# A change to a kernel

A Trainium2 kernel in raw Bass. Each change is traced through the code before it is run; then its result is given, and at the end why.

## The inputs

From the reference program:

~~~python
kernel_name = 'mk_xattn_ffn_d2_seqx_r8_d917f8'
~~~

The reference program's inputs, by name, type and shape:

~~~text
x: float32 [32, 128, 128]
ctx_1024: float32 [32, 77, 128]
mask_SxS2_bk1: bool [128, 77]
mask_BxS2_bf0: bool [32, 77]
L0_xattn_Wq: float32 [128, 128]
L0_xattn_bq: float32 [128]
L0_xattn_Wk: float32 [128, 128]
L0_xattn_bk: float32 [128]
L0_xattn_Wv: float32 [128, 128]
L0_xattn_bv: float32 [128]
L0_xattn_Wo: float32 [128, 128]
L0_xattn_bo: float32 [128]
L0_ffn_Wg: float32 [8, 128]
L0_ffn_W1: float32 [8, 128, 512]
L0_ffn_W2: float32 [8, 512, 128]
L1_xattn_q_w: float32 [128, 128]
L1_xattn_q_b: float32 [128]
L1_xattn_k_w: float32 [128, 128]
L1_xattn_k_b: float32 [128]
L1_xattn_v_w: float32 [128, 128]
L1_xattn_v_b: float32 [128]
L1_xattn_o_w: float32 [128, 128]
L1_xattn_o_b: float32 [128]
L1_ffn_gate_w: float32 [8, 128]
L1_ffn_gate_b: float32 [8]
L1_ffn_w1: float32 [8, 128, 176]
L1_ffn_b1: float32 [8, 176]
L1_ffn_w3: float32 [8, 128, 176]
L1_ffn_b3: float32 [8, 176]
L1_ffn_w2: float32 [8, 176, 128]
L1_ffn_b2: float32 [8, 128]
L1_ffn_sw1: float32 [128, 176]
L1_ffn_sb1: float32 [176]
L1_ffn_sw3: float32 [128, 176]
L1_ffn_sb3: float32 [176]
L1_ffn_sw2: float32 [176, 128]
L1_ffn_sb2: float32 [128]
~~~

## The kernel

This version passes the check below. Parts that the changes do not touch are left out, as marked.

~~~python
from contextlib import ExitStack
import numpy as np
import concourse.bass as bass
from concourse import mybir
F32 = mybir.dt.float32
BF16 = mybir.dt.bfloat16
U8 = mybir.dt.uint8
U32 = mybir.dt.uint32
ALU = mybir.AluOpType
ACT = mybir.ActivationFunctionType
AX = mybir.AxisListType
B, T, D = 32, 128, 128
TK = 77
H, DH = 16, 8
G, J = 4, 4
# ... lines 16 to 23 left out
E = E0
N = B * T
# ... lines 26 to 28 left out
SLOTS = 2 * N // 128 + E
PAST = SLOTS - 2 * N // 128
REGION = N + 128
SHARED = E * REGION + PAST * 128
RW = 132
C_ID, C_HM, C_BAND, C_COS, C_SIN = 0, 128, 136, 216, 344
C_HALF, C_EPS, C_BEFORE, C_SLOT, C_FIRST = 472, 476, 480, 616, 688
C_END = 704
def shape_constants():
# ... lines 38 to 41 left out
    q, k = np.arange(T)[:, None], np.arange(TK)[None, :]
    c[:, C_BAND:C_BAND + TK] = np.where((k < q - WINDOW) | (k > q), MASKED, 0.0)
    half = DH // 2
    freqs = (np.float32(1.0) / np.float32(10000.0) ** (np.arange(half, dtype=np.float32) / np.float32(half)))
    ang = np.arange(T, dtype=np.float32)[None, :] * freqs.astype(np.float32)[p % half][:, None]
    c[:, C_COS:C_COS + T] = np.cos(ang)
    c[:, C_SIN:C_SIN + T] = np.sin(ang) * np.where(p % DH < half, -1.0, 1.0)[:, None]
    c[:, C_HALF:C_HALF + 4] = -0.5
    c[:, C_EPS:C_EPS + 4] = EPS
    c[:, C_BEFORE:C_BEFORE + 128] = p[:, None] < p[None, :]
# ... lines 52 to 104 stand in the diff
    def __init__(self, sem):
        self.sem, self.n = sem, 0
    def mark(self, ins):
        self.n += 1
        ins.then_inc(self.sem, 1)
    def wait(self, eng):
        eng.wait_ge(self.sem, self.n)
    def then(self, eng, ins):
        self.mark(ins)
# ... lines 114 to 119 stand in the diff
        return ctx.enter_context(nc.sbuf_tensor(f"{name}_{layer}", shape, dt))
    def sem(name):
        return ctx.enter_context(nc.semaphore(f"{name}_{layer}"))
    x, cst, identb = st["x"], st["cst"], st["identb"]
    ident = cst[:, C_ID:C_ID + 128]
# ... lines 125 to 127 left out
    wt = {n: W[:, i, :] for i, n in enumerate(names)}
    bias = {n: cols[:, i:i + 1] for i, n in enumerate(names)}
    bv = sb("bv", [128, 128])
    bo = st["parts"][:, NBE + layer * D:NBE + (layer + 1) * D]
# ... lines 132 to 135 left out
    aT, xT, xrT = turned[:, 0:T], turned[:, T:2 * T], [turned[:, (2 + s) * T:(3 + s) * T] for s in range(2)]
    OTs, rden, an, out_rows = sh["OTs"], sh["rden"], sh["an"], st["out_rows"]
    onesb, beforeb = st["onesb"], st["beforeb"]
    key, topv, topi, picked, oh, both = sh["key"], sh["topv"], sh["topi"], sh["picked"], sh["oh"], sh["both"]
    pos, carry, posk, posf, posi = sh["pos"], sh["carry"], sh["posk"], sh["posf"], sh["posi"]
    swap = sh["swap"]
    if rope:
        yc = swap[:, 0:1024].rearrange("p (j k s d) -> p j k s d", j=2, k=2, s=2)
        qcos, qsin = (swap[:, at:at + 2 * T].rearrange("p (s t) -> p s t", s=2) for at in (1024, 1280))
        lg = swap[:, 1536:1664].rearrange("p (g b e) -> p g b e", g=2, b=8)
# ... lines 146 to 163 left out
    S, ptp, M0, M1 = sh["S"], sh["ptp"], sh["M0"], sh["M1"]
# ... lines 165 to 180 left out
    turned_copied = sem("turned_copied")
# ... lines 182 to 200 left out
    scattered = st["scattered"][layer]
    filled = sem("filled")
    if rope:
        shared_out = [sem(f"shared_out{g}") for g in range(LANES)]
        results_in = [sem(f"results_in{i}") for i in range(2)]
        x_taken = sem("x_taken")
        q_set = sem("q_set")
    else:
        mv_set, counts_ready = sem("mv_set"), sem("counts_ready")
    maps_done = sem("maps_done")
# ... lines 211 to 217 stand in the diff
    def row(n):
        return x[:, n, :]
    def fill_up(eng, experts):
        eng.wait_ge(st["maps_ready"], layer + 1)
        for e in experts:
            count = 128 * (1 if e < E - 1 else 1 + PAST)
            first = nc.s_assert_within(eng.value_load(st["fill"][0:1, e:e + 1]), 0, (e + 1) * REGION - 128,
                                       skip_runtime_bounds_check_because="a region has room for all the tokens")
            eng.dma_start(rows[bass.ds(first, count), :], st["filling"][e * 128:e * 128 + count, :]).then_inc(filled, 16)
# ... lines 227 to 233 left out
    def sync(sp):
        def load_results(j):
            wait(sp, x_taken, j - 1)
            for k in range(2):
                sp.dma_start(yc[:, j % 2, k, :, :], w["results"][k * N:(k + 1) * N, :].rearrange("(b p) d -> p b d", p=128)
# ... lines 239 to 246 stand in the diff
        else:
            sp.dma_start(W[:, :, :], w["W"]).then_inc(consts_in, 16)
            sp.dma_start(cols[:, :], w["cols"]).then_inc(consts_in, 16)
            for at, (b0, b1) in enumerate(((0, 2 * KB), (2 * KB, B))):
                sp.dma_start(ctxT[:, b0 * TK:b1 * TK], st["ctxT_dram"][:, b0 * TK:b1 * TK]).then_inc(ctx_in[at], 16)
# ... lines 252 to 256 left out
            for at, (b0, b1) in enumerate(((2, 8), (8, B))):
                sp.dma_start(x[:, b0:b1, :], st["x_dram"][:, b0:b1, :]).then_inc(st["x_in"][1 + at], 16)
# ... lines 259 to 266 left out
        if rope:
            for k in range(START, LAST):
                if k % 2 and live(k + 9):
                    load_results((k + 9) // 2)
                for n in normed_rows(k):
# ... lines 272 to 285 stand in the diff
        sp.dma_start(W[:, :, :], w["W"]).then_inc(consts_in, 16)
        sp.dma_start(cols[:, :], w["cols"]).then_inc(consts_in, 16)
        sp.dma_start(bv[:, :], w["bv"].partition_broadcast(128)).then_inc(consts_in, 16)
        sp.dma_start(gb[:, :], w["gb"].partition_broadcast(128)).then_inc(consts_in, 16)
    def gpsimd(pool):
        steps = Steps(pool_step)
        zero = st["zero"]
        if not rope:
            nc.gpsimd.memset(mv[:, :, :, :], 1.0).then_inc(mv_set, 1)
            steps.then(pool, nc.gpsimd.memset(vm[:, :, :], 0.0))
# ... lines 296 to 298 left out
            steps.then(pool, last)
            nc.gpsimd.memset(out_rows[:, :, :, :], 0.0).then_inc(mv_set, 1)
# ... lines 301 to 306 left out
        def norms(k):
            t = (k + 4) // 2
            pool.wait_ge(mv_ready, t + 1)
            wait(pool, rstd_ready, t)
            means = mv[:, t % 2, :, 0]
            steps.mark(nc.gpsimd.tensor_tensor(negm[:, :], zero[:, 0:4].bitcast(F32), means, ALU.subtract))
            steps.then(pool, nc.gpsimd.tensor_tensor(vare[:, :], mv[:, t % 2, :, 1], cst[:, C_EPS:C_EPS + 4], ALU.add))
            steps.then(pool, nc.gpsimd.tensor_tensor(rstd[:, t % 2, :], vare[:, :], cst[:, C_HALF:C_HALF + 4], ALU.pow))
            nc.gpsimd.tensor_tensor(nmr[:, t % 2, :], negm[:, :], rstd[:, t % 2, :], ALU.mult).then_inc(rstd_ready, 1)
        def keys(n):
            pool.wait_ge(k_turned, n // KB + 1)
            wait(pool, s_ready, n - 1)
            if not rope:
                pool.wait_ge(masks_set, 1)
                steps.mark(nc.gpsimd.tensor_tensor(
                    bias_qk[:, n % 2, :], negA[:, :], negP[:, n * TK:(n + 1) * TK], ALU.add))
            nc.gpsimd.tensor_tensor(
                kexp[:, n % 2, :, :], kT[:, n * TK:(n + 1) * TK].unsqueeze(1).broadcast_to([128, J, TK]),
                cst[:, C_HM:C_HM + J].unsqueeze(2).broadcast_to([128, J, TK]), ALU.mult).then_inc(kexp_ready, 1)
        def padded_values(n):
            pool.wait_ge(v_copied, n // VB + 1)
            wait(pool, pv_done, n - 1)
            own = vm[:, n % 2, :].rearrange("k (b c) -> k b c", c=VW)
            for i in range(2):
                last = nc.gpsimd.tensor_tensor(
                    own[:, :, 2 * 16 * i:2 * 16 * i + DH],
                    vs[:, n, i * 64:(i + 1) * 64].rearrange("k (b d) -> k b d", d=DH),
                    bv[0:TK, i * 64:(i + 1) * 64].rearrange("k (b d) -> k b d", d=DH), ALU.add)
            last.then_inc(vm_ready, 1)
        def take_results(j):
            pool.wait_ge(results_in[j % 2], 32 * (j // 2) + 32)
            y = [yc[:, j % 2, k, :, :] for k in range(2)]
            steps.then(pool, nc.gpsimd.tensor_tensor(y[0], y[0], y[1], ALU.add))
            xb = x[:, 2 * j:2 * j + 2, :]
            nc.gpsimd.tensor_tensor(xb, xb, y[0], ALU.add).then_inc(x_taken, 1)
        def turn_queries(n):
# ... lines 343 to 371 stand in the diff
                turn_queries(k + 1)
            if live(k + 2):
                keys(k + 2)
            for n in sends.get(k, ()):
                scatter(n)
            yield k
    def k_copy(act, c):
        act.wait_ge(k_ready, c + 1)
        if rope:
            nc.scalar.activation(ks[:, k_chunk(c)], k_banks(c)[1], ACT.Identity, bias=bias["kr"])
        nc.scalar.activation(kT[:, k_chunk(c)], k_banks(c)[0], ACT.Identity, bias=bias["k"]).then_inc(k_copied, 1)
# ... lines 383 to 391 stand in the diff
            else:
                v_copy(act, c)
    def scalar(act):
        def normalised(n):
            j = n // 2
            act.wait_ge(rstd_ready, j + 1)
            if live(n - 2):
                act.wait_ge(turned_ready, n - 4 + 3)
            at = n % 2
            nc.scalar.activation(xn[:, n % 2, :], row(n), ACT.Identity, bias=nmr[:, j % 2, at:at + 1],
                                 scale=rstd[:, j % 2, at:at + 1]).then_inc(xn_ready, 1)
# ... lines 403 to 416 stand in the diff
            more = turned_rows(k)
            first = 0 if live(k - 2) else T if live(k + 2) else 2 * T
            end = (2 + len(more)) * T if more else 2 * T if live(k + 2) else T
            nc.scalar.activation(turned[:, first:end], M1[:, first:end], ACT.Copy).then_inc(turned_copied, 1)
        def exps(n, r):
            act.wait_ge(pt_ready, n * G + (r + 1))
            nc.scalar.activation(pT[:, r, :, :], ptp[r % 2][0:TK, :, :], ACT.Exp, scale=SCALE).then_inc(exp_done, 1)
        def ot_copy(n):
# ... lines 425 to 435 stand in the diff
        if not rope:
            for c in range(KCH):
                k_copy(act, c)
        for k in range(START, LAST):
            a = k - 1
            if live(a):
                exps(a, 0)
# ... lines 443 to 449 stand in the diff
            if not rope and -4 <= k < 0:
                v_copy(act, 2 * k + 8)
                v_copy(act, 2 * k + 9)
            if live(a):
                ot_copy(a)
            if live(k + 4):
                normalised(k + 4)
            for n in normed_rows(k):
                router_rows(n)
# ... lines 459 to 466 stand in the diff
        n = min(B, (c + 1) * KB) - c * KB
        tab = [cst[:, at:at + TK].unsqueeze(1).broadcast_to([128, n, TK]) for at in (C_COS, C_SIN)]
# ... lines 469 to 476 left out
        else:
            turns.wait(dve)
            nc.vector.tensor_tensor(kc, kc, kr, ALU.add).then_inc(k_turned, 1)
    def vector(dve):
        steps = Steps(dve_step)
        V = nc.vector
        dve.wait_ge(st["consts_in"], st["n_consts"])
        def do(ins):
            steps.then(dve, ins)
        def norm_stats(k):
            j, p, t = (k + 4) // 2, (k - 4) // 2, (k + 4) // 2
            of = [(s, 2 * j + s) for s in range(2) if live(2 * j)] + [(2 + s, 2 * p + s) for s in range(2) if live(2 * p)]
            if live(2 * j):
                if rope:
                    dve.wait_ge(x_taken, j + 1)
                else:
                    dve.wait_ge(st["x_in"][0 if j == 0 else 1 if j < 4 else 2], 16)
            if live(2 * p):
                dve.wait_ge(products_taken, k + 2)
            for at, n in of:
                last = V.bn_stats(stats[:, at, :], row(n))
            do(last)
            for at, n in of:
                last = V.bn_aggr(mv[:, t % 2, at, :], stats[:, at, :])
            last.then_inc(mv_ready, 1)
        def over_e(a, size):
            return a.unsqueeze(2).broadcast_to([128, size, E])
# ... lines 504 to 522 stand in the diff
            do(V.reciprocal(rtotal[:, 0:size], total[:, 0:size]))
# ... lines 524 to 530 stand in the diff
                do(last)
                for b in range(size):
                    last = V.max_index(topi[:, b0 + b, :], topv[:, b0 + b, :], key[:, g % 2, b, :])
                do(last)
            do(V.tensor_copy(picked[:, :, 0:size], topi[:, b0:b0 + size, 0:2].rearrange("p b k -> p k b")))
            chosen = oh[:, :, 0:size, :]
            do(V.tensor_tensor(chosen, cst[:, C_SLOT:C_SLOT + E].unsqueeze(1).unsqueeze(1).broadcast_to([128, 2, size, E]),
                               picked[:, :, 0:size].unsqueeze(3).broadcast_to([128, 2, size, E]), ALU.is_equal))
            V.tensor_tensor(both[:, 0:size, :], oh[:, 0, 0:size, :], oh[:, 1, 0:size, :], ALU.add).then_inc(both_ready, 1)
            if not rope:
                V.tensor_tensor(gap[:, 0, 0:size], topv[:, b0:b0 + size, 1], topv[:, b0:b0 + size, 0], ALU.subtract).then_inc(shift_ready, 1)
            if rope:
                do(V.tensor_tensor(posk[:, :, 0:size, :], chosen, prob[:, 0:size, :].unsqueeze(1).broadcast_to([128, 2, size, E]), ALU.mult))
# ... lines 544 to 555 stand in the diff
                do(V.tensor_scalar(gap[:, 0, 0:size], gap[:, 1, 0:size], 1.0, None, ALU.add))
                do(V.reciprocal(first, gap[:, 0, 0:size]))
                V.tensor_tensor(second, gap[:, 1, 0:size], first, ALU.mult)
            dve.wait_ge(products_taken, taken)
            do(V.tensor_tensor(posk[:, :, 0:size, :], oh[:, :, 0:size, :],
                               pos[:, 0:size, :].unsqueeze(1).broadcast_to([128, 2, size, E]), ALU.mult))
            do(V.tensor_reduce(posf[:, :, 0:size], posk[:, :, 0:size, :], AX.X, ALU.add))
            V.tensor_copy(posi[:, :, b0:b0 + size], posf[:, :, 0:size]).then_inc(pos_ready, 1)
        def router(k):
# ... lines 565 to 571 stand in the diff
                choose(CHOOSE_AT[layer].index(k))
        def queries(n):
            if not rope:
                return V.tensor_scalar(qT[:, n % 2, :], Qp, bias["q"], None, ALU.add)
            V.scalar_tensor_tensor(qcos[:, n % 2, :], Qp, bias["q"], cst[:, C_COS:C_COS + T], ALU.add, ALU.mult)
            return V.scalar_tensor_tensor(qsin[:, n % 2, :], Qrp, bias["qr"], cst[:, C_SIN:C_SIN + T], ALU.add, ALU.mult)
        def take_products(k):
            dve.wait_ge(products_ready, k + 3)
            if live(k - 2):
                last = V.tensor_tensor(row(k - 2), row(k - 2), Y, ALU.add)
            if live(k + 2):
                last = queries(k + 2)
            for at, n in enumerate(turned_rows(k)):
                last = take_logits(n, at)
            if k in RANK:
                last = place_reads(RANK.index(k))
            last.then_inc(products_taken, 1)
            if k in RANK:
                place(RANK.index(k), k + 3)
# ... lines 591 to 607 left out
        if not rope:
            steps.mark(V.tensor_copy(beforeb[:, :], cst[:, C_BEFORE:C_BEFORE + 128]))
# ... lines 610 to 612 left out
        def before_scores(k):
            if k == -4 and not rope:
# ... lines 615 to 623 left out
                V.tensor_scalar(keepA[:, :], amT8[:, :], -1.0, 1.0, ALU.mult, ALU.add)
                V.tensor_scalar(keepP[:, :], padT8[:, :], -1.0, 1.0, ALU.mult, ALU.add).then_inc(masks_set, 1)
# ... lines 626 to 628 left out
                do(V.reciprocal(isome[:, :], some[:, :]))
                do(V.tensor_tensor(nz[:, :], some[:, :], isome[:, :], ALU.mult))
# ... lines 631 to 637 stand in the diff
            if live(k):
# ... lines 639 to 653 stand in the diff
        do(V.tensor_scalar(cu[:, 1, :], cu[:, 0, :], 7, None, ALU.logical_shift_right))
        do(V.tensor_copy(tmap[:, 1, :], cu[:, 1, :]))
        do(V.tensor_tensor_scan(tmap[:, 2, :], st["one"][:, :], tmap[:, 1, :], 0.0, ALU.mult, ALU.add))
        dve.sem_inc(st["maps_ready"], 1)
        yield LAST
        do(V.tensor_scalar(tmap[:, 3, :], tmap[:, 1, :], -128.0, float(REGION), ALU.mult, ALU.add))
        def by_slot(a):
            return a.unsqueeze(2).broadcast_to([128, SLOTS, E - 1])
        def by_expert(a):
            return a.unsqueeze(1).broadcast_to([128, SLOTS, E - 1])
        slot = cst[:, C_SLOT:C_SLOT + SLOTS]
        slot_e, slot_row = st["slot_f"][:, 0, :], st["slot_f"][:, 1, :]
        do(V.tensor_tensor(big[:, 0, :, 0:E - 1], by_slot(slot), by_expert(tmap[:, 2, 0:E - 1]), ALU.is_ge))
        do(V.tensor_reduce(slot_e, big[:, 0, :, 0:E - 1], AX.X, ALU.add))
        yield LAST + 1
        steps.mark(V.tensor_copy(st["emap"][:, 0:SLOTS], slot_e))
        do(V.tensor_tensor(big[:, 1, :, 0:E - 1], big[:, 0, :, 0:E - 1], by_expert(tmap[:, 3, 0:E - 1]), ALU.mult))
        do(V.tensor_reduce(slot_row, big[:, 1, :, 0:E - 1], AX.X, ALU.add))
        do(V.scalar_tensor_tensor(slot_row, slot, 128.0, slot_row, ALU.mult, ALU.add))
        V.tensor_copy(st["rowmap"][:, 0:SLOTS], slot_row).then_inc(maps_done, 1)
        dve.wait_ge(maps_done, 1)
        yield LAST + 2
    def project_keys(pe, c):
        if rope:
            wait(pe, k_copied, c - 1)
        moving = ctxT[:, k_chunk(c)]
        banks = k_banks(c)
        last = nc.tensor.matmul(banks[0], wt["k"], moving, start=True, stop=True)
# ... lines 682 to 684 left out
    def project_values(pe, c):
        if not rope and c < 2:
            pe.wait_ge(k_copied, KCH)
        wait(pe, v_copied, c - 1)
# ... lines 689 to 692 left out
    def early_products(pe, what, c0, c1):
# ... lines 694 to 700 left out
    def keys_copied(eng):
        eng.wait_ge(k_copied, KCH)
    def tensor(pe):
        def scores(n):
# ... lines 705 to 709 left out
            wait(pe, sub_done, n)
# ... lines 711 to 718 left out
        def transpose_group(n, r):
            if r == 0:
                pe.wait_ge(sub_done, n + 1)
                if n == 0:
                    pe.wait_ge(v_copied, VCH)
            wait(pe, exp_done, n * G + (r - 1))
# ... lines 725 to 727 left out
        def value_group(n, r):
            if r == 0:
                pe.wait_ge(vm_ready, n + 1)
                wait(pe, norm_done, n)
            pe.wait_ge(exp_done, n * G + (r + 1))
            i, s = r // 2, r % 2
            for j in range(J):
                at = (s * J + j) * VW + 16 * i
                last = nc.tensor.matmul(OT[32 * j:32 * j + 32, s * T:(s + 1) * T], vm[:, n % 2, at:at + 32], pT[:, r, j, :],
# ... lines 737 to 739 left out
        def turn_output(n):
            pe.wait_ge(ot_copied, n + 1)
            for s in range(2):
                last = nc.tensor.transpose(O[:, s * T:(s + 1) * T], OTs[:, s, :], ident)
            last.then_inc(o_ready, 1)
        def turn_rows(k):
            wait(pe, products_taken, k + 2)
            if live(k - 2):
                pe.wait_ge(norm_done, k - 1)
                last = nc.tensor.transpose(M1[:, 0:T], an[:, :], ident)
            if live(k + 2):
                pe.wait_ge(xn_ready, k + 3)
# ... lines 752 to 761 stand in the diff
                after = size - b
                last = nc.tensor.matmul(rankp[:, (b + 1) * E:(size + 1) * E], onesb[:, :],
                                        both[:, b:b + 1, :].broadcast_to([128, after, E]), start=False,
# ... lines 765 to 772 stand in the diff
                last = nc.tensor.matmul(Y, st["three"][:, :], bo, start=False, stop=True)
            if live(k + 2):
# ... lines 775 to 777 left out
            for at, _ in enumerate(turned_rows(k)):
                last = nc.tensor.matmul(lgp[:, at * E:(at + 1) * E], xrT[at], st["Wg"][layer][:, :], start=True, stop=True)
            if k in RANK:
                last = ranks(RANK.index(k))
# ... lines 782 to 785 left out
        if not rope:
            for c in range(KCH):
# ... lines 788 to 794 left out
        for k in range(START, LAST):
# ... lines 796 to 799 left out
            if live(k - 2):
# ... lines 801 to 803 left out
            if live(k):
                scores(k)
# ... lines 806 to 812 stand in the diff
                transpose_group(a, 3)
                value_group(a, 0)
# ... lines 815 to 821 stand in the diff
        eng.wait_ge(maps_done, 1)
    def x_updated(dve, n):
# ... lines 824 to 830 stand in the diff
    HU = U // 2
    F = F1 if two else F0
    FC = 2 if two else 4
    UW = 2 * F if two else F
# ... lines 835 to 840 stand in the diff
    three, x, cst, emap, rowmap = st["three"], st["x"], st["cst"], st["emap"], st["rowmap"]
    ident = cst[:, C_ID:C_ID + 128]
# ... lines 843 to 845 left out
    if two:
        hb, hm, h, yg = sh["hb"], sh["hm"], sh["h"], sh["yg"]
    else:
        w1s = sh["w1s"]
    S = sh["S"]
    banks = [S[:, g, :].rearrange("p (a c) -> p a c", c=128) for g in range(G)]
    if two:
# ... lines 853 to 855 left out
    xs_in = [sem(f"xs_in{s}") for s in range(U)]
# ... lines 857 to 859 left out
    yp_ready, ys_ready = sem("yp_ready"), sem("ys_ready")
    ys_out = st["ys_out"][layer]
    if two:
        up_ready, hb_ready, h_ready = sem("up_ready"), sem("hb_ready"), sem("h_ready")
        results_in = [sem(f"results_in{c}") for c in range(B // U)]
        x_done = sem("x_done")
# ... lines 866 to 868 left out
    rows, results = w["rows"], w["results"]
    def wait(eng, s, value):
        if value > 0:
            eng.wait_ge(s, value)
    def live(n):
        return 0 <= n < NS
# ... lines 875 to 878 left out
    def slot_of(b):
        return b if b < FIRST else b + SLOTS
# ... lines 881 to 894 left out
    def load(sp, n):
        s, i = n % U, routed(n)
        wait(sp, xsT_ready, n - (U - 1))
        if routed(n - U) is not None:
            wait(sp, xi_copied, noted_before(n - U + 1))
            wait(sp, ys_ready, n - U + 1)
        if i is not None:
            r = nc.s_assert_within(sp.value_load(rowmap[0:1, i:i + 1]), 0, SHARED - 128,
                                   skip_runtime_bounds_check_because="the map's rows are those of its experts' tiles")
            sp.dma_start(xs[:, s, :], rows[bass.ds(r, 128), :]).then_inc(xs_in[s], 16)
        else:
            r = SHARED + batch_of(n) * 128
            sp.dma_start(xs[:, s, 0:D], rows[r:r + 128, 0:D]).then_inc(xs_in[s], 16)
    def results_stored(sp):
        for s in range(U):
            sp.wait_ge(ys_out[s], 16 * SLOTS // U)
    def combine(sp):
        def load_results(c):
            for k in range(2):
                sp.dma_start(yg[:, k, c * U:(c + 1) * U, :], results[k * N:(k + 1) * N, :].rearrange("(b p) d -> p b d", p=128)
                             [:, c * U:(c + 1) * U, :]).then_inc(results_in[c], 16)
        def store(c):
            sp.wait_ge(x_done, 2 * c + 2)
            sp.dma_start(st["out_dram"][:, c * U:(c + 1) * U, :], x[:, c * U:(c + 1) * U, :]).then_inc(st["x_out"], 16)
# ... lines 919 to 923 left out
        sp.wait_ge(st["x_out"], 16 * CH)
    def gpsimd(pool):
        def note(n):
            s = n % U
            wait(pool, ys_out[s], 16 * sent_before(n))
            pool.wait_ge(xs_in[s], 16 * (n // U) + 16)
            nc.gpsimd.tensor_tensor(xi[:, s:s + 1], xs[:, s, D:D + 1].bitcast(U32), st["zero"][:, 0:1], ALU.add).then_inc(xi_copied, 1)
        def send(n):
            s = n % U
            pool.wait_ge(ys_ready, n + 1)
# ... lines 934 to 941 left out
    def scalar(act):
# ... lines 943 to 960 left out
        for n in range(NS + 1):
# ... lines 962 to 965 left out
            if live(n):
                silu(n)
            yield n
    def vector(dve):
        V = nc.vector
        if two:
            steps = Steps(dve_step)
        def w1_copy(n):
            wait(dve, hT_ready, n - 1)
            V.tensor_copy(w1s[:, n % 2, :], of_expert(W1, expert(dve, n))).then_inc(w1_copied, 1)
        def hidden(n):
            dve.wait_ge(up_ready, n + 1)
            steps.then(dve, V.tensor_copy(hb[:, n % 2, :], up[n % 2][:, 0:F]))
            V.tensor_tensor(hm[:, n % 2, :], hb[:, n % 2, :], up[n % 2][:, F:UW], ALU.mult).then_inc(hb_ready, 1)
        def y_copy(n):
            if routed(n) is not None:
                wait(dve, ys_out[n % U], 16 * sent_before(n))
                dve.wait_ge(yp_ready, n + 1)
                dve.wait_ge(xs_in[n % U], 16 * (n // U) + 16)
                V.tensor_scalar(ys[:, n % U, :], yp, xs[:, n % U, D + 1:D + 2], None, ALU.mult).then_inc(ys_ready, 1)
            else:
                x_updated(dve, batch_of(n))
# ... lines 988 to 993 stand in the diff
            w1_copy(0)
        for n in range(NS + late):
            if two and live(n):
                hidden(n)
            if not two and live(n + 1):
# ... lines 999 to 1014 stand in the diff
        def take(n):
            pe.wait_ge(xs_in[n % U], 16 * (n // U) + 16)
            wait(pe, xsT_copied, n)
            nc.tensor.transpose(xTp, xs[:, n % U, 0:D], ident).then_inc(xsT_ready, 1)
        def widen(n, e):
            pe.wait_ge(xsT_copied, n + 1)
            if two:
                wait(pe, hb_ready, n - 1)
# ... lines 1023 to 1030 left out
        def turn_hidden(n):
            pe.wait_ge(h_ready, n + 1)
            wait(pe, hT_copied, n)
            for c in range(FC):
                last = nc.tensor.transpose(hTp[0][:, c, :], h[:, n % 2, c * 128:(c + 1) * 128], ident)
            last.then_inc(hT_ready, 1)
        def narrow(n, e):
            pe.wait_ge(hT_copied, n + 1)
            wait(pe, ys_ready, n)
# ... lines 1040 to 1064 left out
def build(nc, dram):
    with ExitStack() as ctx:
        def sb(name, shape, dt=F32):
            return ctx.enter_context(nc.sbuf_tensor(name, shape, dt))
        def pb(name, shape):
            return ctx.enter_context(nc.psum_tensor(name, shape, F32))
# ... lines 1071 to 1074 left out
              "out_rows": sb("out_rows", [128, RING, 2, RW]), "onesb": sb("onesb", [128, 128], BF16),
# ... lines 1076 to 1087 left out
        half = E * F0
# ... lines 1089 to 1103 left out
              "carry": sb("carry", [128, 2, E]), "posk": sb("posk", [128, 2, 8, E]), "posf": sb("posf", [128, 2, 8]),
# ... lines 1105 to 1124 left out
        st["scattered"] = [[ctx.enter_context(nc.semaphore(f"scattered{l}_{g}")) for g in range(LANES)] for l in range(2)]
        st["ys_out"] = [[ctx.enter_context(nc.semaphore(f"ys_out{l}_{s}")) for s in range(8)] for l in range(2)]
        rows = [nc.dram_tensor(f"rows{l}", (SHARED + l * N, RW), F32, kind="Internal").ap() for l in range(2)]
        results = [nc.dram_tensor(f"results{l}", (2 * N + (E + PAST) * 128, D), F32, kind="Internal").ap() for l in range(2)]
# ... lines 1129 to 1131 left out
        a0 = attention(nc, st, 0, {**{k: dram[f"a0_{k}"] for k in names + ("am", "amT", "pad", "padT")},
                                   "rows": rows[0], "prefetch": prefetch})
        e0 = experts(nc, st, 0, {**w0, "rows": rows[0], "results": results[0]}, a0["maps_set"], a0["x_updated"])
        a1 = attention(nc, st, 1, {**{k: dram[f"a1_{k}"] for k in names}, "gb": dram["e1_gb"], "rows": rows[1],
                                   "results": results[0], "prefetch": []})
        e1 = experts(nc, st, 1, {**w1, "rows": rows[1], "results": results[1]}, a1["maps_set"], a1["x_updated"])
        def run(part):
            for _ in part:
                pass
        def with_slots(part, slots):
            for k in part:
                for _ in range(SLOTS_AT.get(k, 0)):
# ... lines 1144 to 1147 left out
        def _(sp):
# ... lines 1149 to 1154 left out
            run(a0["sync"](sp))
            a1["early_loads"](sp)
            a0["rows_in_place"](sp)
            for n in range(SLOTS):
                e0["load"](sp, n)
# ... lines 1160 to 1175 stand in the diff
            e1["combine"](sp)
        @block.gpsimd
        def _(pool):
# ... lines 1179 to 1185 left out
            run(a0["gpsimd"](pool))
            e0["gpsimd"](pool)
            run(a1["gpsimd"](pool))
            e1["gpsimd"](pool)
# ... lines 1190 to 1197 stand in the diff
        def _(dve):
            dve.wait_ge(st["consts_in"], st["n_consts"])
            nc.vector.tensor_copy(st["identb"][:, :], st["cst"][:, C_ID:C_ID + 128]).then_inc(st["ident_ready"], 1)
            run(a0["vector"](dve))
            for n in e0["vector"](dve):
                if 0 <= n - 4 < 3 * KCH:
                    a1["turn_keys"](dve, n - 4)
            with_slots(a1["vector"](dve), e1["vector"](dve))
# ... lines 1206 to 1213 stand in the diff
def layout(v):
    a = {k: np.asarray(t) for k, t in v.items()}
    lanes = np.arange(D).reshape(2, 2, J, DH).transpose(1, 2, 0, 3).reshape(D)
    swap = np.arange(D).reshape(H, 2, DH // 2)[:, ::-1].reshape(D)
    out = {"x": a["x"], "cst": shape_constants()}
    out["dest"] = (np.arange(2)[None, None] * N + np.arange(B)[None, :, None] * T + np.arange(T)[:, None, None]).astype(np.uint32)
    out["filling"] = np.zeros(((E + PAST) * 128, RW), np.uint32)
    out["filling"][:, D] = 2 * N + np.arange((E + PAST) * 128)
    out["filling"] = out["filling"].view(np.float32)
    out["ctxT"] = a["ctx_1024"].transpose(2, 0, 1).reshape(D, B * TK)
    q = "L0_xattn_"
    out["a0_W"] = np.stack([a[q + n].T for n in ("Wq", "Wk", "Wv")] + [a[q + "Wo"].T[lanes]], 1)
# ... lines 1226 to 1228 left out
    out["a0_am"], out["a0_amT"], out["a0_pad"], out["a0_padT"] = mask, mask.T, pad.reshape(-1), pad.T
    q = "L1_xattn_"
    out["a1_W"] = np.stack([a[q + n + "_w"].T for n in "qkv"] + [a[q + "o_w"].T[lanes]] + [a[q + n + "_w"][swap].T for n in "qk"], 1)
    out["a1_cols"] = np.stack([a[q + n + "_b"] for n in "qkvo"] + [a[q + n + "_b"][swap] for n in "qk"], 1)
    out["a1_bv"] = a[q + "v_b"]
    out["e0_Wg"] = a["L0_ffn_Wg"].T
    out["e0_W1"] = a["L0_ffn_W1"].transpose(1, 0, 2)
    out["e0_W2"] = a["L0_ffn_W2"].reshape(E0, F0 // 128, 128, D).transpose(2, 0, 1, 3)
# ... lines 1237 to 1247 left out
def kernel(**inputs):
# ... lines 1249 to 1252 left out
    dram = {k: nc.dram_tensor(f"in_{k}", t.shape, mybir.dt.from_np(t.dtype), kind="ExternalInput").ap()
            for k, t in arrays.items()}
    dram["out"] = nc.dram_tensor("out_x", (B, T, D), F32, kind="ExternalOutput").ap()
# ... lines 1256 to 1258 left out
~~~

## The check

Each version is built for the chip and then run in the instruction-level simulator with its race detector on. The run must end, and the outputs must be finite and agree with the reference within bounds. A version can fail by a data race, a semaphore race, a deadlock, NaN or inf, wrong values, a read of memory that it has not written, or a refusal by the build. The simulator fills memory that was never written with NaN and refuses most reads of bytes that still belong to an earlier tile. The race detector takes semaphore waits and drains, with what follows from them, as order. Queue order serves between TensorE's matmuls and transposes, except in the row-tile case below; on another engine it does not order a compute instruction's write after an earlier compute instruction's read, whatever the distance. It also counts as data races, when nothing orders them, two engines on one PSUM bank and 32-partition quadrant, reads included; two matmuls from different row tiles of one tiling mode into one bank and quadrant; and two Pool instructions in which different Q7 cores both read or both write the same 16 partitions, the cores being counted from each operand's start partition. A wait on an engine's compute instruction covers its earlier compute instructions. Most reads of SBUF or PSUM bytes last written under another tensor's name are refused, padding included.

## Change 1, to the kernel above

~~~diff
--- before.py
+++ after.py
@@ -52,53 +52,56 @@
     c[:, C_SLOT:C_SLOT + SLOTS] = np.arange(SLOTS)
     c[:, C_FIRST:C_FIRST + E] = np.arange(E) * REGION
     return c
-GROUPS = ((0, 4, 0), (4, 4, 4), (8, 4, 8), (12, 4, 12), (16, 4, 0), (20, 4, 4), (24, 4, 8), (28, 2, 12), (30, 2, 14))
+GROUPS_AT = (
+    ((0, 4, 0), (4, 4, 4), (8, 4, 8), (12, 4, 12), (16, 4, 0), (20, 2, 4), (22, 2, 6), (24, 2, 8), (26, 2, 10), (28, 4, 12)),
+    ((0, 4, 0), (4, 4, 4), (8, 4, 8), (12, 4, 12), (16, 4, 0), (20, 2, 4), (22, 2, 6), (24, 4, 8), (28, 4, 12)))
 RING = 16
 LANES = 4
-SOFTMAX_AT = ((), (9, 13, 17, 21, 25, 29, 32, 34, 35))
-KEYS_AT = ((), (10, 14, 18, 22, 26, 30, 32, 34, 35))
-CHOOSE_AT = ((9, 13, 17, 21, 25, 29, 32, 34, 35), (11, 15, 19, 23, 27, 31, 32, 34, 35))
-RANK_AT = ((10, 14, 18, 22, 26, 30, 33, 35, 36), (12, 16, 20, 24, 28, 32, 33, 35, 36))
+SOFTMAX_AT = ((), (9, 13, 17, 21, 25, 27, 29, 32, 34))
+KEYS_AT = ((), (10, 14, 18, 22, 26, 28, 30, 32, 34))
+CHOOSE_AT = ((9, 13, 17, 21, 25, 27, 29, 31, 32, 34), (11, 15, 19, 23, 27, 29, 31, 32, 34))
+RANK_AT = ((10, 14, 18, 22, 26, 28, 30, 32, 33, 35), (12, 16, 20, 24, 28, 30, 32, 33, 35))
 KB = 6
 KCH = -(-B // KB)
 VB = 4
 VCH = B // VB
 VW = 48
 LAST = 40
-SHARED_FIRST = 26
+SHARED_FIRST = 18
 FIRST_LOADS_AT = 27
-FRONT_AT = {32: ("k", 0, 2), 33: ("k", 2, 4), 34: ("k", 4, 6), 35: ("v", 0, 4), 36: ("v", 4, 8)}
-SLOTS_AT = {32: 2, 33: 3, 34: 3, 35: 3, 36: 3, 37: 2, 40: 1, 41: 1, 42: 1}
+FRONT_AT = {33: (("k", 0, 2),), 35: (("k", 2, KCH), ("v", 0, VCH))}
+COPIES_AT = {34: (("k", 0, 2),), 35: (("k", 2, KCH), ("fill", 0, 0), ("v", 0, VCH))}
+SLOTS_AT = {33: 3, 34: 4, 35: 2, 40: 1, 41: 1, 42: 1}
 def live(n):
     return 0 <= n < B
-def group_of(n):
-    return [g for g, (b0, size, _) in enumerate(GROUPS) if b0 <= n < b0 + size][0]
-def ring_slot(n):
-    b0, _, at = GROUPS[group_of(n)]
+def group_of(groups, n):
+    return [g for g, (b0, size, _) in enumerate(groups) if b0 <= n < b0 + size][0]
+def ring_slot(groups, n):
+    b0, _, at = groups[group_of(groups, n)]
     return at + n - b0
-def tenant_before(g):
-    _, size, at = GROUPS[g]
+def tenant_before(groups, g):
+    _, size, at = groups[g]
     for h in range(g - 1, -1, -1):
-        if GROUPS[h][2] < at + size and at < GROUPS[h][2] + GROUPS[h][1]:
+        if groups[h][2] < at + size and at < groups[h][2] + groups[h][1]:
             return h
     return None
-def in_lane(g):
-    return sum(size for i, (_, size, _) in enumerate(GROUPS) if i % LANES == g % LANES and i <= g)
+def in_lane(groups, g):
+    return sum(size for i, (_, size, _) in enumerate(groups) if i % LANES == g % LANES and i <= g)
 def turned_rows(k):
-    if k == B + 3:
-        return [B - 2, B - 1]
-    return [k - 5] if live(k - 5) and k < B + 3 else []
+    if k > B:
+        return {B + 1: [B - 4, B - 3], B + 2: [B - 2, B - 1]}.get(k, [])
+    return [k - 5] if live(k - 5) else []
 def normed_rows(k):
-    if k == B + 2:
-        return [B - 2, B - 1]
-    return [k - 4] if live(k - 4) and k < B + 2 else []
+    if k >= B:
+        return {B: [B - 4, B - 3], B + 1: [B - 2, B - 1]}.get(k, [])
+    return [k - 4] if live(k - 4) else []
 def sent_in(layer):
     plan, queue = {}, []
     for k in range(LAST):
-        for g, (b0, size, _) in enumerate(GROUPS):
-            if RANK_AT[layer][g] == k - 1:
+        for g, (b0, size, _) in enumerate(GROUPS_AT[layer]):
+            if RANK_AT[layer][g] == (k if k > B else k - 1) or k == B + 1 and RANK_AT[layer][g] == B:
                 queue += range(b0, b0 + size)
-        take = 1 if k < B - 3 else 2 if k < B else 3 if k < LAST - 3 else len(queue)
+        take = 1 if k < B - 3 else 2 if k <= B else len(queue)
         plan[k], queue = queue[:take], queue[take:]
     return plan
 class Steps:
@@ -114,6 +117,7 @@
         self.wait(eng)
 def attention(nc, st, layer, w):
     rope = layer == 1
+    groups = GROUPS_AT[layer]
     START = -6 if rope else -4
     ctx, sh = st["ctx"], st["shared"]
     def sb(name, shape, dt=F32):
@@ -211,7 +215,7 @@
     n_const = 16 * (4 if rope else 3 + 4)
     rows = w["rows"]
     RANK = RANK_AT[layer]
-    ENDS = [b0 + size for b0, size, _ in GROUPS]
+    ENDS = [b0 + size for b0, size, _ in groups]
     def wait(eng, s, value):
         if value > 0:
             eng.wait_ge(s, value)
@@ -239,8 +243,8 @@
                              [:, 2 * j:2 * j + 2, :]).then_inc(results_in[j % 2], 16)
         def store_shared(n):
             sp.wait_ge(rows_ready, n + 1)
-            sp.dma_start(rows[SHARED + n * 128:SHARED + (n + 1) * 128, 0:D], out_rows[:, ring_slot(n), 0, 0:D])\
-                .then_inc(shared_out[group_of(n) % LANES], 16)
+            sp.dma_start(rows[SHARED + n * 128:SHARED + (n + 1) * 128, 0:D], out_rows[:, ring_slot(groups, n), 0, 0:D])\
+                .then_inc(shared_out[group_of(groups, n) % LANES], 16)
         if rope:
             load_results(0)
             load_results(1)
@@ -272,14 +276,14 @@
                     store_shared(n)
                 yield k
     def rows_stored(eng, g):
-        eng.wait_ge(shared_out[g % LANES], 16 * in_lane(g))
+        eng.wait_ge(shared_out[g % LANES], 16 * in_lane(groups, g))
     def rows_in_place(sp):
         if rope:
             fill_up(sp, range(E))
         else:
             fill_up(sp, range(E - 1, E // 2 - 1, -1))
-        for g in range(len(GROUPS) - LANES, len(GROUPS)):
-            sp.wait_ge(scattered[g % LANES], 32 * in_lane(g))
+        for g in range(len(groups) - LANES, len(groups)):
+            sp.wait_ge(scattered[g % LANES], 32 * in_lane(groups, g))
         sp.wait_ge(filled, 16 * E)
         maps_set(sp)
     def early_loads(sp):
@@ -343,29 +347,31 @@
             pool.wait_ge(products_taken, n + 1)
             nc.gpsimd.tensor_tensor(qT[:, n % 2, :], qcos[:, n % 2, :], qsin[:, n % 2, :], ALU.add).then_inc(q_set, 1)
         def index(g):
-            b0, size, at = GROUPS[g]
+            b0, size, at = groups[g]
             pool.wait_ge(rows_ready, b0 + size)
-            h = tenant_before(g)
+            h = tenant_before(groups, g)
             if h is not None:
-                pool.wait_ge(scattered[h % LANES], 32 * in_lane(h))
+                pool.wait_ge(scattered[h % LANES], 32 * in_lane(groups, h))
             nc.gpsimd.tensor_tensor(out_rows[:, at:at + size, :, D:D + 1].bitcast(U32), st["dest"][:, b0:b0 + size, :].unsqueeze(3),
                                     zero[:, 0:1].unsqueeze(1).unsqueeze(1).broadcast_to([128, size, 2, 1]), ALU.add)\
                 .then_inc(idx_set, 1)
         def scatter(n):
-            g = group_of(n)
-            if n == GROUPS[g][0]:
+            g = group_of(groups, n)
+            if n == groups[g][0]:
                 index(g)
                 pool.wait_ge(pos_ready, g + 1)
                 pool.wait_ge(idx_set, g + 1)
             for k in range(2):
                 nc.gpsimd.indirect_dma_start(rows[:, :], bass.IndirectOffsetOnAxis(posi[:, k, n:n + 1], 0),
-                                             out_rows[:, ring_slot(n), k, :], None).then_inc(scattered[g % LANES], 16)
+                                             out_rows[:, ring_slot(groups, n), k, :], None).then_inc(scattered[g % LANES], 16)
         sends = sent_in(layer)
         for k in range(START, LAST):
             if rope and k % 2 and live(k + 5):
                 take_results((k + 5) // 2)
-            if k % 2 == 0 and -4 <= k <= B + 2:
+            if k % 2 == 0 and -4 <= k <= B:
                 norms(k)
+            if k == B + 1:
+                norms(B + 2)
             if live(k):
                 padded_values(k)
             if rope and live(k + 1):
@@ -383,9 +389,11 @@
     def v_copy(act, c):
         act.wait_ge(v_ready, c + 1)
         nc.scalar.activation(vs[:, c * VB:(c + 1) * VB, :], ptp[c % 2][0:TK, :, :], ACT.Copy).then_inc(v_copied, 1)
-    def early_copies(act, what, c0, c1):
+    def early_copies(act, what, c0, c1, first_fill):
         if (what, c0) == ("k", 0):
             act.wait_ge(consts_in, n_const)
+        if what == "fill":
+            first_fill(act, range(E // 2))
         for c in range(c0, c1):
             if what == "k":
                 k_copy(act, c)
@@ -403,14 +411,14 @@
         def router_rows(n):
             p = n // 2
             act.wait_ge(rstd_ready, p + 5)
-            g = group_of(n)
-            h = tenant_before(g)
+            g = group_of(groups, n)
+            h = tenant_before(groups, g)
             if h is not None:
-                act.wait_ge(scattered[h % LANES], 32 * in_lane(h))
+                act.wait_ge(scattered[h % LANES], 32 * in_lane(groups, h))
                 if rope:
-                    act.wait_ge(shared_out[h % LANES], 16 * in_lane(h))
+                    act.wait_ge(shared_out[h % LANES], 16 * in_lane(groups, h))
             at = 2 + n % 2
-            nc.scalar.activation(out_rows[:, ring_slot(n), :, 0:D], row(n).unsqueeze(1).broadcast_to([128, 2, D]), ACT.Identity,
+            nc.scalar.activation(out_rows[:, ring_slot(groups, n), :, 0:D], row(n).unsqueeze(1).broadcast_to([128, 2, D]), ACT.Identity,
                                  bias=nmr[:, p % 2, at:at + 1], scale=rstd[:, p % 2, at:at + 1]).then_inc(rows_ready, 1)
         def turned_copy(k):
             act.wait_ge(turned_ready, k + 3)
@@ -425,11 +433,11 @@
             act.wait_ge(pv_done, n + 1)
             nc.scalar.activation(OTs[:, :, :], OT.rearrange("p (s q) -> p s q", s=2), ACT.Copy).then_inc(ot_copied, 1)
         def second_exp(g):
-            size = GROUPS[g][1]
+            size = groups[g][1]
             act.wait_ge(shift_ready, g + 1)
             nc.scalar.activation(gap[:, 1, 0:size], gap[:, 0, 0:size], ACT.Exp).then_inc(prob_ready, 1)
         def router_exp(g):
-            size = GROUPS[g][1]
+            size = groups[g][1]
             act.wait_ge(shift_ready, g + 1)
             nc.scalar.activation(prob[:, 0:size, :], shift[:, 0:size, :], ACT.Exp).then_inc(prob_ready, 1)
         act.wait_ge(consts_in, n_const)
@@ -443,7 +451,7 @@
                 exps(a, 1)
                 exps(a, 2)
                 exps(a, 3)
-            if -2 <= k <= B + 3:
+            if -2 <= k <= B + 2:
                 turned_copy(k)
             if not rope and k - 1 in CHOOSE_AT[0]:
                 second_exp(CHOOSE_AT[0].index(k - 1))
@@ -459,8 +467,6 @@
             if rope and k in SOFTMAX_AT[1]:
                 router_exp(SOFTMAX_AT[1].index(k))
             yield k
-        if not rope:
-            fill_up(act, range(E // 2))
     turns = Steps(turn_step) if rope else None
     def turn_keys(dve, i):
         c, part = i // 3, i % 3
@@ -504,19 +510,19 @@
         def over_b(a, size):
             return a.unsqueeze(1).broadcast_to([128, size, E])
         def take_logits(n, at):
-            g = group_of(n)
+            g = group_of(groups, n)
             logits = lgp[:, at * E:(at + 1) * E]
             if rope:
-                return V.tensor_copy(lg[:, g % 2, n - GROUPS[g][0], :], logits)
+                return V.tensor_copy(lg[:, g % 2, n - groups[g][0], :], logits)
             do(V.max(topv[:, n, :], logits))
             return V.max_index(topi[:, n, :], topv[:, n, :], logits)
         def shift_logits(g):
-            size = GROUPS[g][1]
+            size = groups[g][1]
             logits = lg[:, g % 2, 0:size, :]
             do(V.tensor_reduce(best[:, 0:size], logits, AX.X, ALU.max))
             V.tensor_tensor(shift[:, 0:size, :], logits, over_e(best[:, 0:size], size), ALU.subtract).then_inc(shift_ready, 1)
         def softmax_logits(g):
-            size = GROUPS[g][1]
+            size = groups[g][1]
             pg, kg = prob[:, 0:size, :], key[:, g % 2, 0:size, :]
             dve.wait_ge(prob_ready, g + 1)
             do(V.tensor_reduce(total[:, 0:size], pg, AX.X, ALU.add))
@@ -524,7 +530,7 @@
             do(V.tensor_tensor(pg, pg, over_e(rtotal[:, 0:size], size), ALU.mult))
             do(V.tensor_tensor(kg, pg, over_b(gb[:, :], size), ALU.add))
         def choose(g):
-            b0, size, at = GROUPS[g]
+            b0, size, at = groups[g]
             if rope:
                 for b in range(size):
                     last = V.max(topv[:, b0 + b, :], key[:, g % 2, b, :])
@@ -544,12 +550,12 @@
                 do(V.tensor_reduce(out_rows[:, at:at + size, :, D + 1].rearrange("p b k -> p k b"), posk[:, :, 0:size, :],
                                    AX.X, ALU.add))
         def place_reads(g):
-            size = GROUPS[g][1]
+            size = groups[g][1]
             ranks = rankp[:, 0:(size + 1) * E].rearrange("p (b e) -> p b e", e=E)
             V.tensor_tensor(pos[:, 0:size, :], ranks[:, 0:size, :], over_b(carry[:, g % 2, :], size), ALU.add)
             return V.tensor_tensor(carry[:, (g + 1) % 2, :], carry[:, g % 2, :], ranks[:, size, :], ALU.add)
         def place(g, taken):
-            b0, size, at = GROUPS[g]
+            b0, size, at = groups[g]
             if not rope:
                 first, second = (out_rows[:, at:at + size, c, D + 1] for c in range(2))
                 dve.wait_ge(prob_ready, g + 1)
@@ -565,7 +571,14 @@
             if k in SOFTMAX_AT[layer] + KEYS_AT[layer] + CHOOSE_AT[layer]:
                 dve.wait_ge(products_taken, k + (2 if k < B else 3))
             if rope and k in SOFTMAX_AT[1]:
-                shift_logits(SOFTMAX_AT[1].index(k))
+                new = SOFTMAX_AT[1].index(k)
+                if CHOOSE_AT[1][new - 1] == k:
+                    choose(new - 1)
+                shift_logits(new)
+                if KEYS_AT[1][new] == k:
+                    softmax_logits(new)
+                    choose(new)
+                return
             if rope and k in KEYS_AT[1]:
                 softmax_logits(KEYS_AT[1].index(k))
             if k in CHOOSE_AT[layer]:
@@ -631,7 +644,7 @@
         for k in range(START, LAST):
             if live(k - 2):
                 normalise(k - 2)
-            if k % 2 == 0 and -4 <= k <= B + 2:
+            if k % 2 == 0 and -4 <= k <= B:
                 norm_stats(k)
             if k < 0:
                 before_scores(k)
@@ -639,15 +652,17 @@
                 softmax_shift(k)
             if k < B:
                 router(k)
-            if -2 <= k <= B + 4:
+            if -2 <= k <= B + 3:
                 take_products(k)
             if k >= B:
                 router(k)
+            if k == B + 1:
+                norm_stats(B + 2)
             yield k
         steps.wait(dve)
         fill, tmap, cu, big = st["fill"], st["tiles"], st["tiles_u"], sh["big"]
         first = cst[:, C_FIRST:C_FIRST + E]
-        end = carry[:, len(GROUPS) % 2, :]
+        end = carry[:, len(groups) % 2, :]
         do(V.tensor_copy(fill[:, :], end))
         do(V.tensor_tensor(tmap[:, 0, :], end, first, ALU.subtract))
         do(V.tensor_scalar(cu[:, 0, :], tmap[:, 0, :], 127.0, None, ALU.add))
@@ -752,10 +767,10 @@
                 last = nc.tensor.transpose(M1[:, T:2 * T], xn[:, k % 2, :], ident)
             for at, n in enumerate(turned_rows(k)):
                 pe.wait_ge(rows_ready, n + 1)
-                last = nc.tensor.transpose(M1[:, (2 + at) * T:(3 + at) * T], out_rows[:, ring_slot(n), 0, 0:D], ident)
+                last = nc.tensor.transpose(M1[:, (2 + at) * T:(3 + at) * T], out_rows[:, ring_slot(groups, n), 0, 0:D], ident)
             last.then_inc(turned_ready, 1)
         def ranks(g):
-            size = GROUPS[g][1]
+            size = groups[g][1]
             pe.wait_ge(both_ready, g + 1)
             nc.tensor.matmul(rankp[:, 0:size * E], beforeb[:, :], both[:, 0:size, :], start=True, stop=False, skip_group_check=True)
             for b in range(size):
@@ -765,8 +780,8 @@
                                         stop=(b == size - 1), skip_group_check=True)
             return last
         def products(k):
-            wait(pe, turned_copied, min(k, B + 3) + 3)
-            if k == B + 4:
+            wait(pe, turned_copied, min(k, B + 2) + 3)
+            if k == B + 3:
                 pe.wait_ge(products_taken, k + 2)
             if live(k - 2):
                 nc.tensor.matmul(Y, aT, wt["o"], start=True, stop=False)
@@ -806,7 +821,7 @@
             if live(a):
                 transpose_group(a, 0)
                 transpose_group(a, 1)
-            if -2 <= k <= B + 3:
+            if -2 <= k <= B + 2:
                 turn_rows(k)
             if live(a):
                 transpose_group(a, 2)
@@ -815,7 +830,7 @@
                 value_group(a, 1)
                 value_group(a, 2)
                 value_group(a, 3)
-            if -2 <= k <= B + 4:
+            if -2 <= k <= B + 3:
                 products(k)
             yield k
     def maps_set(eng):
@@ -824,7 +839,7 @@
         dve.wait_ge(products_taken, n + 5)
     return {"sync": sync, "gpsimd": gpsimd, "scalar": scalar, "vector": vector, "tensor": tensor, "early_loads": early_loads,
             "early_copies": early_copies, "turn_keys": turn_keys, "early_products": early_products, "keys_copied": keys_copied,
-            "rows_stored": rows_stored, "rows_in_place": rows_in_place, "x_updated": x_updated, "maps_set": maps_set}
+            "rows_stored": rows_stored, "rows_in_place": rows_in_place, "x_updated": x_updated, "maps_set": maps_set, "fill_up": fill_up}
 def experts(nc, st, layer, w, maps_set, x_updated):
     two = layer == 1
     U = 8
@@ -835,6 +850,7 @@
     FIRST = SHARED_FIRST if two else 0
     NS = SLOTS + (B if two else 0)
     CH = B // U
+    ADDS_AT = {FIRST + SLOTS + 8: 0, FIRST + SLOTS + 10: 1, FIRST + SLOTS + 12: 2}
     ctx, sh = st["ctx"], st["shared"]
     def sem(name):
         return ctx.enter_context(nc.semaphore(f"{name}_e{layer}"))
@@ -988,6 +1004,14 @@
                 dve.wait_ge(yp_ready, n + 1)
                 xb = x[:, batch_of(n), :]
                 V.tensor_tensor(xb, xb, yp, ALU.add).then_inc(ys_ready, 1)
+        def add_results(c):
+            dve.wait_ge(results_in[c], 32)
+            for half in range(2):
+                b0 = c * U + half * HU
+                dve.wait_ge(ys_ready, slot_of(b0 + HU - 1) + 1)
+                xb = x[:, b0:b0 + HU, :]
+                steps.then(dve, V.tensor_tensor(xb, xb, yg[:, 0, b0:b0 + HU, :], ALU.add))
+                V.tensor_tensor(xb, xb, yg[:, 1, b0:b0 + HU, :], ALU.add).then_inc(x_done, 1)
         late = 2 if two else 1
         if not two:
             dve.wait_ge(st["weights_in"], st["n_weights"])
@@ -999,16 +1023,11 @@
                 w1_copy(n + 1)
             if live(n - late):
                 y_copy(n - late)
+            if two and n in ADDS_AT:
+                add_results(ADDS_AT[n])
             yield n
         if two:
-            for c in range(CH):
-                dve.wait_ge(results_in[c], 32)
-                for half in range(2):
-                    b0 = c * U + half * HU
-                    dve.wait_ge(ys_ready, slot_of(b0 + HU - 1) + 1)
-                    xb = x[:, b0:b0 + HU, :]
-                    steps.then(dve, V.tensor_tensor(xb, xb, yg[:, 0, b0:b0 + HU, :], ALU.add))
-                    V.tensor_tensor(xb, xb, yg[:, 1, b0:b0 + HU, :], ALU.add).then_inc(x_done, 1)
+            add_results(CH - 1)
     def tensor(pe):
         pe.wait_ge(st["weights_in"], st["n_weights"])
         pe.wait_ge(st["bias_in"], 16)
@@ -1160,16 +1179,16 @@
             e0["results_stored"](sp)
             for k in a1["sync"](sp):
                 if k == FIRST_LOADS_AT:
-                    a1["rows_stored"](sp, 0)
+                    for g in range(2):
+                        a1["rows_stored"](sp, g)
                     for n in range(8):
                         e1["load"](sp, n)
-                if k == B + 1:
-                    a1["rows_stored"](sp, 1)
-            a1["rows_stored"](sp, 2)
+            for g in range(2, 5):
+                a1["rows_stored"](sp, g)
             for n in range(8, SHARED_FIRST):
                 e1["load"](sp, n)
             a1["rows_in_place"](sp)
-            for g in range(len(GROUPS) - LANES, len(GROUPS)):
+            for g in range(len(GROUPS_AT[1]) - LANES, len(GROUPS_AT[1])):
                 a1["rows_stored"](sp, g)
             for n in range(SHARED_FIRST, SLOTS + B):
                 e1["load"](sp, n)
@@ -1190,8 +1209,8 @@
         @block.scalar
         def _(act):
             for k in a0["scalar"](act):
-                if k in FRONT_AT:
-                    a1["early_copies"](act, *FRONT_AT[k])
+                for what, c0, c1 in COPIES_AT.get(k, ()):
+                    a1["early_copies"](act, what, c0, c1, a0["fill_up"])
             run(e0["scalar"](act))
             with_slots(a1["scalar"](act), e1["scalar"](act))
         @block.vector
@@ -1206,8 +1225,8 @@
         @block.tensor
         def _(pe):
             for k in a0["tensor"](pe):
-                if k in FRONT_AT:
-                    a1["early_products"](pe, *FRONT_AT[k])
+                for what, c0, c1 in FRONT_AT.get(k, ()):
+                    a1["early_products"](pe, what, c0, c1)
             a1["keys_copied"](pe)
             run(e0["tensor"](pe))
             with_slots(a1["tensor"](pe), e1["tensor"](pe))
~~~

### Trace

1. The hunks, in order.
- `GROUPS` becomes `GROUPS_AT` per layer, with new `SOFTMAX_AT`, `KEYS_AT`, `CHOOSE_AT`, `RANK_AT`. These set ring slots of `out_rows` and the lanes of `scattered` and `shared_out`.
- `SHARED_FIRST` is 18; `FRONT_AT`, `COPIES_AT`, `SLOTS_AT`, `turned_rows`, `normed_rows`, `sent_in` change.
- `store_shared`, `rows_stored`, `rows_in_place`, `index`, `scatter`, `router_rows` use `groups`.
- `norms(B + 2)` and `norm_stats(B + 2)` run at k = 33; turned work ends one step sooner.
- `early_copies` takes the fill of layer 0.
- `router` has a merged rope branch.
- `add_results` moves into the expert loop through `ADDS_AT`.
- SP waits for stored groups 0 and 1 at k = 27, and 2 to 4 after its loop.

2. Tail schedule. `turned_rows` gives 27 at k=32, [28,29] at 33 and [30,31] at 34. `normed_rows` gives 27 at 31, [28,29] at 32 and [30,31] at 33. `norm_stats(34)` needs rows 30 and 31. Row 31 is updated by `take_products(33)`, and the added call waits `products_taken` for 36, the count from k=-2 to 33. `norms(34)` on Pool then makes the twentieth `rstd_ready`; `router_rows(30)` needs 15+5 = 20. Counts agree.

3. Router, layer 1. At k=27, `CHOOSE_AT[1][4]` is 27, so `choose(4)` precedes `shift_logits(5)`. At k=29, `choose(5)` precedes `shift_logits(6)`. At k=32, group 7 (rows 24 to 27) is shifted and chosen after `take_products(32)` took row 27; ACT issues `router_exp(7)` in its own k=32. At k=34, group 8 has rows 28 to 31, taken at 33 and 34. Ranks at 33 and 35 follow. In layer 0, `choose(7)` at 31 has rows 24 and 25 from 29 and 30; `choose(8)` at 32 has row 27 because router follows the products there. No group is chosen too early.

4. Sends. Layer 0: group 4 enters at k=27, group 5 at 29, group 6 at 31, groups 7 and 8 at 33 (the extra clause for rank 32 and the rule for 33), group 9 at 35. Layer 1: group 5 at 31, groups 6 and 7 at 33, group 8 at 35. Each enters once. Pool at k=33 waits for `pos_ready` of rank 33; that needs ACT's rows 28 and 29, whose statistics came at k=32. No cycle appears.

5. Tenants and lanes of `scattered`. In the earlier code groups 4 to 7 had tenant g-4, the same lane. Now group 6 sits at slot 6 with tenant 1, but its lane is 6 % 4 = 2. Could its scatters help the wait `scattered[2] >= 32 * in_lane(2)` = 128 meant for group 2?
Layer 0: group 6 is ranked at k=30. PE `products(30)` waits `turned_copied`, which ACT raises in k=30, after `router_rows(24)` in k=28 had waited `scattered[2]` for 128. `pos_ready` 7 follows, then the scatters. The value is known before they start.
Group 7 (lane 3, tenant 2): ACT waits `scattered[3]` for 128 in `router_rows(28)` at k=32. Pool scatters group 7 at k=33 behind `norms(34)`, whose `mv_ready` follows `products_taken` 36, which needs ACT's `turned_copy(33)`. Ordered. Layer 1 ranks group 6 at 32 and also sends 6 and 7 at 33, so the same chain covers them.

6. Lanes of `shared_out`, layer 1. Here the increment belongs to SP's `store_shared(n)`, which waits only `sp.wait_ge(rows_ready, n + 1)`. Group 2 is batches 8 to 11, four stores into `shared_out[2]`, 64 in all. Group 6 is batches 22 and 23, with `shared_out[group_of(groups, n) % LANES]` again `shared_out[2]`.
Does anything show group 2's stores complete before stores 22 and 23 start? `router_rows(22)` computes `tenant_before(groups, 6)` = 1 and waits `shared_out[1] >= 64`. It then raises `rows_ready` to 23, and SP issues store 22 at k=26 and store 23 at k=27. Neither path names `shared_out[2]`.
The first wait on that semaphore is ACT's `router_rows(24)` at k=28, tenant 2: `act.wait_ge(shared_out[h % LANES], 16 * in_lane(groups, h))`, that is 64. By then six stores may be adding: four of group 2 and two of group 6, up to 96. For instance three stores of group 2 plus store 22 give 64 with one store of group 2 still reading slot 8 to 11.

7. Can queue order rescue this? All six stores are issued from SP. The Trainium skill's DMA page says completion is not FIFO per issuing engine, and that two DMAs in flight sharing one semaphore can satisfy a wait before the earlier has landed. Scatter waits do not help: they track Pool's DMAs. `load_results` waits `x_taken`, which Pool raises from `results_in`, not from `shared_out`. `rows_stored(sp, 0)` and `(sp, 1)` at k=27 come after both stores were issued and look at lanes 0 and 1 only.

8. The same fault on lane 3. Group 3 is batches 12 to 15 and group 7 is 24 to 27. `router_rows(24)` waits lane 2, so store 24 at SP's k=28 starts with lane 3 unobserved; `router_rows(28)` at k=32 waits `shared_out[3]` for 64. Lane 0 and lane 1 close: `router_rows(16)` and `router_rows(20)` wait on their own lanes before `rows_ready` admits stores 16 and 20, so `rows_stored` for 0 and 1 is sound. `rows_stored(2)` and `(3)` later ask for the same 64.

9. Consequence. The wait on lane 2 guards an ACT write of `out_rows[:, 8, :, 0:D]` against SP's earlier DMA read. The increments that can meet it are likely unordered with it, so the semaphore is likely the first thing at fault, with the overwrite as its possible result.

10. Front and fill. PE projects key chunks 0 and 1 after k=33, and ACT copies them at 34. At 35 ACT copies the other keys, fills, then copies values. The fill waits `maps_ready` from DVE, which needs no PE work after `products(35)`. PE may pause on `v_copied`, without a cycle. Some bank assignments and lines of `early_products` are left out, so their bank overlap is not judged.

11. Expert side. `ADDS_AT` is {98: 0, 100: 1, 102: 2}. Chunk 2 needs `slot_of(23)` = 95, so `ys_ready` 96, and `y_copy(100)` has been issued. SP's last load, 103, needs `xsT_ready` 96 and imposes no `ys_ready` wait since slot 95 is a shared one. Shared slots 0 to 17 lie in groups 0 to 4, all waited. The waits ahead of `load_results` in `combine` are left out; the printed lines show no cycle.

12. Weighing. The tail, router and scatter lanes hold. The store lanes do not: groups 6 and 7 of layer 1 reuse lanes 2 and 3 while their tenants are on lanes 1 and 2, leaving the 64-waits open to two groups' increments. This is structural rather than a matter of timing. The forecast is a semaphore race on `shared_out2`, in layer 1.

Verdict before the run: it fails with a semaphore race (chance of passing: 13 in 100).

### Result

The version failed with a semaphore race.

~~~text
SemaphoreRace: SP (I-944) waits for semaphore $223 shared_out0_1 >= 128, which can be met by SP (I-902) (incremented it to 96), SP (I-904) (incremented it to 112), SP (I-906) (incremented it to 128) and also by SP (I-936) (incremented it to 160), SP (I-938) (incremented it to 176), SP (I-940) (incremented it to 192): on hardware the wait may pass after either.
~~~

## Trying a fix

Step 8 declared lane 0 closed, but the message names it. `rows_stored(sp, 4)` after SP's loop waits `shared_out[0]` for 16 * (4 + 4) = 128. Increments to 96, 112 and 128 belong to group 4's stores; those to 160, 176 and 192 are group 8's, rows 28 to 31, total 192. SP issued both groups earlier, and nothing observed group 4's end before group 8 began. The range `range(2, 5)` set it off by adding group 4's wait. The new grouping also has waits for 64 on lanes 2 and 3 (steps 6 and 8). A repair can order each group's stores after its lane's previous group. A wait in `store_shared` covers every lane without more semaphores.

~~~diff
--- before.py
+++ after.py
@@ -243,4 +243,7 @@
                              [:, 2 * j:2 * j + 2, :]).then_inc(results_in[j % 2], 16)
         def store_shared(n):
+            g = group_of(groups, n)
+            if g >= LANES and n == groups[g][0]:
+                rows_stored(sp, g - LANES)
             sp.wait_ge(rows_ready, n + 1)
             sp.dma_start(rows[SHARED + n * 128:SHARED + (n + 1) * 128, 0:D], out_rows[:, ring_slot(groups, n), 0, 0:D])\
~~~

Before rows 16, 20, 22, 24 and 28, SP waits for its lane's earlier total: 64, 64, 64, 64 and 128. Later increments then follow the counted ones, so the waits of SP and ACT on all four lanes have one meaning. The awaited stores are already issued, so no cycle arises. The final totals 192, 96, 96 and 128 stay. The remaining risk is a second fault, chiefly in the early products' banks, whose lines are left out. Chance of passing: 82 in 100.

The patched version passed the check.

The run confirms that the patched version passes in the simulator; it was not run on a chip. It does not test the waits on lanes 2 and 3 singly. The patch cures the fault by ordering the stores. The waits before rows 16 and 20 repeat order that `router_rows` already gave. It gives up overlapping the stores of group 8 with unfinished ones of group 4, and those of groups 6 and 7 with unfinished ones of groups 2 and 3 where nothing else kept them apart.

## Why change 1 failed

A wait for a partial total is safe when an uncounted increment is ordered after the wait or after the increments that it counts. The Trainium skill's DMA page agrees that two in-flight DMAs sharing a semaphore can satisfy a wait early. The earlier kernel never waited for group 4; its last lane 0 wait was the full total, 160. By the message, on hardware the wait may pass before all of group 4's stores have landed; whether an expert load of batch 16 or 17 would then read too early is not shown.

The trace in hindsight. The mechanism was right, but the reported wait was missed: the trace blamed waits for 64 on lanes 2 and 3. Step 7 gives the rule that decided it.

Step 8 is false for lane 0 in "Lane 0 and lane 1 close": it follows lane 0 up to group 4 and leaves out group 8. Step 12's "forecast is a semaphore race on `shared_out2`" did not come out, because the message names a wait on another lane.

The message does not test lanes 2 and 3. SP issues `load_results(15)` after the stores of groups 2 and 3, and `rows_ready` for row 22 follows its completion through `x_taken` and `rstd_ready`. The Trainium skill's DMA page has each DMA engine's increment land after that engine's earlier writes, so this may already order the two lanes. Whether they were open, as steps 6 to 8 say, is not shown. In the patched version SP waits for group 2 before store 22 and for group 3 before store 24.

Steps 10 and 11 leaned on left-out lines. Step 11's "all waited" also leaned on the wait that the message names, without counting group 8's increments.

To carry over. When groups share a DMA semaphore by index modulo a lane count and the grouping or the waits move, list for each wait every increment on that lane that it does not count. Each of those must be ordered after the wait or after the increments that the wait counts; waiting for the partial total before the next group's DMAs on the lane start is one way. A partial total that no wait names, like group 4's in the earlier kernel, needs none.
